# A change to a kernel

A Trainium2 kernel in raw Bass. Each change is traced through the code before it is run; then its result is given, and at the end why.

## The inputs

From the reference program:

~~~python
kernel_name = 'mk_decoder_postln_d2_seqx_r4_55ddc0'
~~~

The reference program's inputs, by name, type and shape:

~~~text
x: float32 [2, 1024, 256]
ctx_1024: float32 [2, 64, 256]
fside_BxSxS2_0: float32 [2, 1024, 64]
L0_attn_w_in: float32 [768, 256]
L0_attn_b_in: float32 [768]
L0_attn_conv_w: float32 [768, 3]
L0_attn_conv_b: float32 [768]
L0_attn_w1: float32 [64, 33]
L0_attn_b1: float32 [64]
L0_attn_w2: float32 [512, 64]
L0_attn_b2: float32 [512]
L0_attn_filt_bias: float32 [2, 256]
L0_attn_filt_decay: float32 [2, 256]
L0_attn_w_out: float32 [256, 256]
L0_attn_b_out: float32 [256]
L0_xattn_Wq: float32 [256, 256]
L0_xattn_bq: float32 [256]
L0_xattn_Wk: float32 [256, 256]
L0_xattn_bk: float32 [256]
L0_ffn_slot_init: float32 [64, 256]
L0_ffn_w1: float32 [512, 128]
L0_ffn_b1: float32 [128]
L0_ffn_w2: float32 [128, 64]
L0_ffn_b2: float32 [64]
L0_ffn_tau: float32 [1]
L0_ffn_Wih: float32 [768, 256]
L0_ffn_Whh: float32 [768, 256]
L0_ffn_bih: float32 [768]
L0_ffn_bhh: float32 [768]
L0_ffn_wq: float32 [256, 64]
L0_ffn_bq: float32 [64]
L0_ffn_wk: float32 [256, 64]
L0_ffn_bk: float32 [64]
L0_ffn_wv: float32 [256, 256]
L0_ffn_bv: float32 [256]
L0_ffn_ln_g: float32 [256]
L0_ffn_ln_b: float32 [256]
L0_ffn_wvp: float32 [256, 256]
L0_ffn_bvp: float32 [256]
L0_ffn_wo: float32 [256, 256]
L0_ffn_bo: float32 [256]
L1_attn_in_proj_w: float32 [768, 256]
L1_attn_in_proj_b: float32 [768]
L1_attn_out_proj_w: float32 [256, 256]
L1_attn_out_proj_b: float32 [256]
L1_xattn_Wq: float32 [256, 256]
L1_xattn_bq: float32 [256]
L1_xattn_Wk: float32 [256, 256]
L1_xattn_bk: float32 [256]
L1_xattn_Wv: float32 [256, 256]
L1_xattn_bv: float32 [256]
L1_xattn_beta_risk: float32 []
L1_xattn_beta_prio: float32 []
L1_xattn_beta_impl: float32 []
L1_ffn_gate_weight: float32 [32, 256]
L1_ffn_e_score_correction_bias: float32 [32]
L1_ffn_experts_gate_up: float32 [32, 256, 256]
L1_ffn_experts_down: float32 [32, 256, 128]
L1_ffn_shared_gate_w: float32 [256, 256]
L1_ffn_shared_up_w: float32 [256, 256]
L1_ffn_shared_down_w: float32 [256, 256]
~~~

## The kernel

This version passes the check below. Parts that the changes do not touch are left out, as marked.

~~~python
from contextlib import ExitStack
import math
import numpy as np
import concourse.bass as bass
from concourse import mybir
F32 = mybir.dt.float32
F32R = mybir.dt.float32r
ALU = mybir.AluOpType
ACT = mybir.ActivationFunctionType
AX = mybir.AxisListType
B, L, D = 2, 1024, 256
TOK = B * L
P = 128
TILES = TOK // P
UNITS = TILES // 2
GROUPS = TILES // 4
KD = D // P
BANK = 512
BLOCKS = L // P
# ... lines 20 to 25 left out
ALL_E = EXPERTS + SHARED
# ... lines 27 to 48 left out
    def chain(self, ins):
        self.mark(ins)
        self.wait()
# ... lines 52 to 85 left out
def cross_weights(nc, d, m, scope, layer):
# ... lines 87 to 95 left out
    sb = lambda n, shape: scope.enter_context(nc.sbuf_tensor(f"x{layer}_{n}", shape, F32))
# ... lines 97 to 138 left out
def slot_weights(nc, d, m, scope):
    R = B * SLOTS
# ... lines 141 to 168 left out
def load_table(a, m, function):
    at = m.tables_loaded = m.tables_loaded + 1
    a.activation(m.unread[:, at:at + 1], m.eps[:, 0:1], function)
def norm_state(nc, m, scope, tag):
    s = Record()
    s.st = scope.enter_context(nc.sbuf_tensor(f"{tag}_st", [P, 2, 2, 6], F32))
    s.mv = scope.enter_context(nc.sbuf_tensor(f"{tag}_mv", [P, UNITS, 2, 2], F32))
    s.std = scope.enter_context(nc.sbuf_tensor(f"{tag}_std", [P, UNITS, 2], F32))
    s.rstd = scope.enter_context(nc.sbuf_tensor(f"{tag}_rstd", [P, UNITS, 2], F32))
    s.shift = scope.enter_context(nc.sbuf_tensor(f"{tag}_shift", [P, UNITS, 2], F32))
    s.out_done, s.summed, s.stats, s.root, s.scaled, s.normed_first, s.normed_second, s.turned, s.xt_done = (
        new_semaphore(nc, m, f"{tag}_{n}") for n in
        ("out_done", "summed", "stats", "root", "scaled", "normed_first", "normed_second", "turned", "xt_done"))
    return s
def norm_sum(v, dve, m, s, u, bank, first=lambda: None):
    x = m.X[:, 2 * u:2 * u + 2, :]
    if bank is not None:
        v.wait_ge(s.out_done, u + 1)
        first()
        v.tensor_tensor(x, m.PS[:, bank, :].rearrange("p (i d) -> p i d", i=2), x, ALU.add).then_inc(s.summed, 1)
        v.wait_ge(s.summed, u + 1)
    for i in range(2):
        dve.mark(v.bn_stats(s.st[:, u % 2, i, :], m.X[:, 2 * u + i, :]))
    dve.wait()
    for i in range(2):
        v.bn_aggr(s.mv[:, u, i, :], s.st[:, u % 2, i, :]).then_inc(s.stats, 1)
def norm_root(a, m, s, u):
    a.wait_ge(s.stats, 2 * u + 2)
    a.activation(s.std[:, u, :], s.mv[:, u, :, 1], ACT.Sqrt, bias=m.eps[:, 0:1]).then_inc(s.root, 1)
def norm_scale(v, dve, s, u):
    v.wait_ge(s.root, u + 1)
    dve.chain(v.reciprocal(s.rstd[:, u, :], s.std[:, u, :]))
    v.scalar_tensor_tensor(s.shift[:, u, :], s.mv[:, u, :, 0], -1.0, s.rstd[:, u, :],
                           ALU.mult, ALU.mult).then_inc(s.scaled, 1)
def norm_first(v, m, s, u):
    v.wait_ge(s.scaled, u + 1)
    x = m.X[:, 2 * u, :]
    v.tensor_scalar(x, x, s.rstd[:, u, 0:1], s.shift[:, u, 0:1], ALU.mult, ALU.add).then_inc(s.normed_first, 1)
def norm_second(a, m, s, u):
    a.wait_ge(s.scaled, u + 1)
    x = m.X[:, 2 * u + 1, :]
    a.activation(x, x, ACT.Identity, bias=s.shift[:, u, 1:2], scale=s.rstd[:, u, 1:2]).then_inc(s.normed_second, 1)
def wait_normed(eng, s, units):
    eng.wait_ge(s.normed_first, units)
    eng.wait_ge(s.normed_second, units)
# ... lines 214 to 239 left out
def convolution_state(nc, m, scope):
    cv = Record()
    sb = lambda n, shape: scope.enter_context(nc.sbuf_tensor(f"cv_{n}", shape, F32))
# ... lines 243 to 328 left out
def hyena_prepare(nc, d, m):
# ... lines 330 to 336 left out
    with ExitStack() as scope:
        sem = lambda n: new_semaphore(nc, m, f"pj_{n}")
        sb = lambda n, shape: scope.enter_context(nc.sbuf_tensor(f"pj_{n}", shape, F32))
        W, padded, taps = sb("w", [P, KD, 3 * D]), sb("padded", [P, 2, B, L + 2]), sb("taps", [P, 2, B, L])
        pe, w1, w2 = sb("pe", [EMB, L]), sb("w1", [EMB, 64]), sb("w2", [65, 2 * D])
        negt, rate, shift = sb("negt", [P, BLOCKS]), sb("rate", [P, 2 * D]), sb("shift", [P, 2 * D])
# ... lines 343 to 356 left out
        with nc.Block(no_gpsimd_drain=True) as block:
            @block.sync
            def _(sp):
# ... lines 360 to 367 left out
                sp.dma_start(shift[:, :], rows_of(d["hy_fbias"])).then_inc(out_loaded, 16)
# ... lines 369 to 372 left out
            def _(pool):
# ... lines 374 to 379 left out
                pool.tensor_tensor(H[:, :, :], H[:, :, :], shift[:, :].unsqueeze(1).to_broadcast([P, BLOCKS, 2 * D]),
# ... lines 381 to 431 left out
            def _(a):
                def decays(first):
                    for i in range(first, first + 4):
# ... lines 435 to 521 left out
def hyena_convolve(nc, d, m):
# ... lines 523 to 534 left out
    with ExitStack() as scope:
        sem = lambda n: new_semaphore(nc, m, f"cv_{n}")
        sb = lambda n, shape: scope.enter_context(nc.sbuf_tensor(f"cv_{n}", shape, F32))
# ... lines 538 to 542 left out
        kept, products, joined, inverses, held, sums, combined, started, scaled, pool_added, added, pool_updated = (
            sem(n) for n in ("kept", "products", "joined", "inverses", "held", "sums", "combined", "started", "scaled",
                             "pool_added", "added", "pool_updated"))
        def combine(eng, k, which):
            eng.wait_ge(sums, 8 * (k + 1))
            if k:
                eng.wait_ge(added, PER_ORDER * (k // 2) + len(SECONDS) * (k % 2))
                eng.wait_ge(started, len(FIRSTS) * ((k + 1) // 2))
                if k > 1:
                    eng.wait_ge(scaled, 4 * (k // 2))
# ... lines 553 to 561 left out
        with nc.Block(no_gpsimd_drain=True) as block:
# ... lines 563 to 608 left out
            def _(a):
# ... lines 610 to 625 left out
                def scale_last(o):
                    a.wait_ge(combined, 16 * o + 16)
                    for n, (block_, g, factor) in enumerate(theirs(FIRSTS) + theirs(SECONDS)):
                        a.activation(T[:, 0, n, :], G[g], ACT.Copy, scale=factor(1)).then_inc(scaled, 1)
# ... lines 630 to 636 left out
                for o in range(ORDERS):
                    if o:
                        a.wait_ge(scaled, 4 * o)
# ... lines 640 to 648 left out
            def _(pool):
# ... lines 650 to 664 left out
                for o in range(ORDERS):
# ... lines 666 to 679 left out
                    for n in range(4):
                        block_ = Y[:, POOL_UPDATES[n % 2], :]
                        pool.wait_ge(scaled, 4 * o + n + 1)
# ... lines 683 to 754 left out
def hyena_out(nc, d, m):
    banks = (4, 5)
    with ExitStack() as scope:
# ... lines 758 to 762 left out
        with nc.Block(no_gpsimd_drain=True) as block:
# ... lines 764 to 812 left out
            def _(a):
                for u in range(UNITS + 3):
# ... lines 815 to 821 left out
                    if 2 <= u <= UNITS + 1:
                        norm_second(a, m, s, u - 2)
# ... lines 824 to 830 left out
            def _(v):
                dve = Steps(v, step)
                for u in range(UNITS + 1):
                    if u < UNITS:
                        v.wait_ge(biased, u + 1)
                        norm_sum(v, dve, m, s, u, u % 4)
                    if u >= 1:
                        norm_scale(v, dve, s, u - 1)
                        norm_first(v, m, s, u - 1)
def cross_attend(nc, d, m, layer):
# ... lines 841 to 843 left out
    with ExitStack() as scope:
        sem = lambda n: new_semaphore(nc, m, f"{tag}_{n}")
        sb = lambda n, shape: scope.enter_context(nc.sbuf_tensor(f"{tag}_{n}", shape, F32))
# ... lines 847 to 859 left out
        with nc.Block(no_gpsimd_drain=True) as block:
# ... lines 861 to 938 left out
            def _(a):
# ... lines 940 to 945 left out
                load_table(a, m, ACT.Sqrt)
                for g in range(GROUPS + 2):
# ... lines 948 to 956 left out
                    if 1 <= g <= GROUPS:
                        for u in (2 * g - 2, 2 * g - 1):
                            norm_root(a, m, s, u)
                        for u in (2 * g - 2, 2 * g - 1):
                            norm_second(a, m, s, u)
# ... lines 962 to 966 left out
            def _(v):
# ... lines 968 to 974 left out
                def shift(g):
# ... lines 976 to 987 left out
                def weigh(g):
# ... lines 989 to 991 left out
                    dve.chain(v.reciprocal(den[:, g, :], den[:, g, :]))
                    v.tensor_tensor(W[:, 4 * g:4 * g + 4, b * KEYS:(b + 1) * KEYS], sg,
                                    den[:, g, :].unsqueeze(2).to_broadcast([P, 4, KEYS]), ALU.mult).then_inc(weighted, 1)
                for g in range(GROUPS):
                    shift(g)
# ... lines 997 to 999 left out
                for g in range(GROUPS):
                    for u in (2 * g, 2 * g + 1):
                        norm_sum(v, dve, m, s, u, 3 + u % 3)
                    if g + 2 < GROUPS:
                        weigh(g + 2)
                    for u in (2 * g, 2 * g + 1):
                        norm_scale(v, dve, s, u)
                    for u in (2 * g, 2 * g + 1):
                        norm_first(v, m, s, u)
# ... lines 1009 to 1015 left out
def slot_route(nc, d, m):
    with ExitStack() as scope:
        sem = lambda n: new_semaphore(nc, m, f"sr_{n}")
        sb = lambda n, shape: scope.enter_context(nc.sbuf_tensor(f"sr_{n}", shape, F32))
# ... lines 1020 to 1028 left out
        with nc.Block(no_gpsimd_drain=True) as block:
# ... lines 1030 to 1036 left out
            def _(t):
# ... lines 1038 to 1060 left out
                def collect(g):
# ... lines 1062 to 1069 left out
                    for i in range(4 * g, 4 * g + 4):
                        first, last = i == 0, i == TILES - 1
                        t.matmul(m.PS[:, 6, 0:D], m.AL[:, i, :], m.X[:, i, :], start=first, stop=last)
                        t.matmul(m.PS[:, 7, 0:1], m.AL[:, i, :], m.ones[:, 0:1], start=first, stop=last)
# ... lines 1074 to 1081 left out
            def _(a):
# ... lines 1083 to 1089 left out
                load_table(a, m, ACT.Gelu)
# ... lines 1091 to 1104 left out
            def _(v):
# ... lines 1106 to 1111 left out
                v.reciprocal(tau[:, :], tau[:, :]).then_inc(tau_step, 1)
                v.wait_ge(tau_step, 3)
                def pick(g):
# ... lines 1115 to 1131 left out
                    dve.chain(v.reciprocal(den[:, q, :], den[:, q, :]))
# ... lines 1133 to 1139 left out
def slot_update(nc, d, m):
    R = B * SLOTS
    with ExitStack() as scope:
        sem = lambda n: new_semaphore(nc, m, f"su_{n}")
        sb = lambda n, shape: scope.enter_context(nc.sbuf_tensor(f"su_{n}", shape, F32))
# ... lines 1145 to 1150 left out
        AB, ABT, y, st, mv, std = sb("ab", [P, R]), sb("abT", [P, R]), sb("y", [P, D]), sb("st", [P, 6]), sb("mv", [P, 2]), sb("std", [P, 1])
        yT, sv, svT = sb("yT", [P, KD, R]), sb("sv", [P, D]), sb("svT", [P, KD, R])
        step, zeroed, bo_added = sem("step"), sem("zeroed"), sem("bo_added")
        names = ("si", "si_turned", "siT", "gates", "rz_in", "rz", "cell_in", "cell", "new", "new_turned", "newT", "qkv",
                 "qk", "val", "scores", "top", "exps", "ab", "ab_turned", "abT", "comm", "stats", "root", "y",
                 "y_turned", "yT", "values", "sv", "sv_turned", "svT", "out")
        made = {n: sem(n) for n in names}
        with nc.Block(no_gpsimd_drain=True) as block:
# ... lines 1159 to 1217 left out
            def _(a):
# ... lines 1219 to 1226 left out
                load_table(a, m, ACT.Exp)
# ... lines 1228 to 1236 left out
                a.activation(std[:, :], mv[:, 1:2], ACT.Sqrt, bias=m.eps[:, 0:1]).then_inc(made["root"], 1)
# ... lines 1238 to 1240 left out
            def _(v):
# ... lines 1242 to 1244 left out
                dve.chain(v.reciprocal(den[:, :], den[:, :]))
# ... lines 1246 to 1266 left out
                dve.chain(v.reciprocal(sm[:, :], sm[:, :]))
# ... lines 1268 to 1274 left out
                v.bn_aggr(mv[:, :], st[:, :]).then_inc(made["stats"], 1)
                v.wait_ge(made["root"], 1)
                dve.chain(v.reciprocal(std[:, :], std[:, :]))
                v.wait_ge(made["stats"], 1)
                dve.chain(v.tensor_scalar(y[:, :], y[:, :], mv[:, 0:1], std[:, 0:1], ALU.subtract, ALU.mult))
# ... lines 1280 to 1313 left out
def norm_scalar_step(a, m, s, u, banks):
    if u < UNITS:
        norm_root(a, m, s, u)
    if 1 <= u <= UNITS:
        norm_second(a, m, s, u - 1)
# ... lines 1319 to 1323 left out
def norm_vector_side(v, dve, m, s):
    for u in range(UNITS + 1):
        if u < UNITS:
            norm_sum(v, dve, m, s, u, u % 4)
        if u >= 1:
            norm_scale(v, dve, s, u - 1)
            norm_first(v, m, s, u - 1)
def axis_attend(nc, d, m):
    J = TILES // B
    with ExitStack() as outer:
        OT = outer.enter_context(nc.sbuf_tensor("OT", [P, KD, TOK], F32))
        with ExitStack() as scope:
            sem = lambda n: new_semaphore(nc, m, f"aa_{n}")
            sb = lambda n, shape: scope.enter_context(nc.sbuf_tensor(f"aa_{n}", shape, F32))
# ... lines 1338 to 1346 left out
            with nc.Block(no_gpsimd_drain=True) as block:
# ... lines 1348 to 1412 left out
                def _(v):
# ... lines 1414 to 1434 left out
                    def weigh(j):
# ... lines 1436 to 1438 left out
                        dve.chain(v.reciprocal(den[:, q, :, :], den[:, q, :, :]))
# ... lines 1440 to 1458 left out
def axis_out(nc, d, m, OT):
    banks = (4, 5)
    with ExitStack() as scope:
# ... lines 1462 to 1466 left out
        with nc.Block(no_gpsimd_drain=True) as block:
# ... lines 1468 to 1502 left out
                        copy_folded(a, m, 7)
            @block.vector
            def _(v):
                dve = Steps(v, step)
                for u in range(UNITS + 1):
                    if u < UNITS:
                        v.wait_ge(biased, u + 1)
                        norm_sum(v, dve, m, s, u, u % 4)
                    if u >= 1:
                        norm_scale(v, dve, s, u - 1)
                        norm_first(v, m, s, u - 1)
def expert_weights(nc, m, mem):
    sb = lambda n, shape, dt=F32: mem.enter_context(nc.sbuf_tensor(n, shape, dt))
    m.XS = [sb(f"XT_{z}", [P, KD, TOK], F32R) for z in ("high", "low")]
    m.GU, m.DN = [sb(f"gu{h}", [P, KD, 2 * P]) for h in range(2)], [sb(f"dn{h}", [P, D]) for h in range(2)]
    m.GUS = [[sb(f"gu{h}{z}", [P, KD, 2 * P], F32R) for z in ("high", "low")] for h in range(2)]
    m.DNS = [[sb(f"dn{h}{z}", [P, D], F32R) for z in ("high", "low")] for h in range(2)]
    m.gate, m.score = sb("gate", [P, KD, EXPERTS]), sb("score", [P, TILES, EXPERTS])
    m.w_loaded, m.w_high, m.w_split = ([new_semaphore(nc, m, f"w_{n}{h}") for h in range(2)] for n in ("loaded", "high", "split"))
    m.gate_loaded, m.logits, m.x_high, m.x_low, m.scored = (
        new_semaphore(nc, m, n) for n in ("gate_loaded", "logits", "x_high", "x_low", "scored"))
def load_expert(sp, d, m, it, h):
    sp.dma_start(m.GU[h][:, :, :], d["guT"][2 * it + h].rearrange("(k p) n -> p k n", p=P)).then_inc(m.w_loaded[h], 16)
    sp.dma_start(m.DN[h][:, :], d["dnT"][2 * it + h]).then_inc(m.w_loaded[h], 16)
def weights_high(a, m, it, h):
    a.wait_ge(m.w_loaded[h], it * 32 + 32)
    for dst, src in ((m.GUS[h][0], m.GU[h]), (m.DNS[h][0], m.DN[h])):
        a.activation(dst[:], src[:], ACT.Copy).then_inc(m.w_high[h], 1)
def weights_low(pool, m, it, h):
    pool.wait_ge(m.w_high[h], 2 * it + 2)
    for dst, src in ((m.GUS[h], m.GU[h]), (m.DNS[h], m.DN[h])):
        pool.tensor_tensor(dst[1][:], src[:], dst[0][:].bitcast(F32), ALU.subtract).then_inc(m.w_split[h], 1)
def x_high(a, m, g):
    part = slice(g * BANK, (g + 1) * BANK)
    a.activation(m.XS[0][:, :, part], m.XT[:, :, part], ACT.Copy).then_inc(m.x_high, 1)
def x_low(pool, m, g):
    part = slice(g * BANK, (g + 1) * BANK)
    pool.wait_ge(m.x_high, g + 1)
    pool.tensor_tensor(m.XS[1][:, :, part], m.XT[:, :, part], m.XS[0][:, :, part].bitcast(F32),
                       ALU.subtract).then_inc(m.x_low, 1)
def gate_logits(t, m, g, bank):
    for i in range(4 * g, 4 * g + 4):
        for k in range(KD):
            ins = t.matmul(m.PS[:, bank, i * EXPERTS:(i + 1) * EXPERTS], m.XT[:, k, i * P:(i + 1) * P], m.gate[:, k, :],
                           start=k == 0, stop=k == KD - 1)
    ins.then_inc(m.logits, 1)
def experts(nc, d, m):
    ROUNDS = ALL_E // 2
    UPR = 2 * GROUPS
    GS = EXPERTS // GROUPS_E
    PARTS = ((0, 0), (0, 1), (1, 0))
    out = d["out"].rearrange("(i p) d -> p i d", p=P)
    with ExitStack() as scope:
        sem = lambda n: new_semaphore(nc, m, f"ex_{n}")
        sb = lambda n, shape, dt=F32: scope.enter_context(nc.sbuf_tensor(f"ex_{n}", shape, dt))
        C = sb("c", [P, TILES, EXPERTS])
        SI, H = sb("si", [P, 2, BANK]), sb("h", [P, 2, BANK])
        HS = [sb(f"h{z}", [P, 2, BANK], F32R) for z in ("high", "low")]
        ebias, biased_score = sb("ebias", [P, EXPERTS]), sb("biased", [P, TILES, EXPERTS])
        group, group_rest, group_top = sb("group", [P, TILES, 12]), sb("group_rest", [P, TILES, 12]), sb("group_top", [P, TILES, 8])
        masked, rest, top, den = sb("masked", [P, TILES, EXPERTS + 2]), sb("rest", [P, TILES, EXPERTS + 2]), sb("top", [P, TILES, 8]), sb("den", [P, TILES])
        s = norm_state(nc, m, scope, "ln")
        gu_done, silu_done, prod_done, high_done, h_done, down_done, acc_done = (
            sem(n) for n in ("gu", "silu", "prod", "high", "h", "down", "acc"))
        loaded, step, stored = sem("loaded"), sem("step"), sem("stored")
        with nc.Block(no_gpsimd_drain=True) as block:
            @block.sync
            def _(sp):
                sp.dma_start(ebias[:, :], rows_of(d["e_bias"])).then_inc(loaded, 16)
                with sp.Fori(1, ROUNDS) as it:
                    for h in range(2):
                        sp.wait_ge(m.w_split[h], 2 * it)
                        load_expert(sp, d, m, it, h)
                for u in range(0, UNITS, 2):
                    wait_normed(sp, s, u + 2)
                    sp.dma_start(out[:, 2 * u:2 * u + 4, :], m.X[:, 2 * u:2 * u + 4, :]).then_inc(stored, 16)
                sp.wait_ge(stored, 16 * UNITS // 2)
            @block.gpsimd
            def _(pool):
                x_low(pool, m, GROUPS - 1)
# ... lines 1583 to 1588 stand in the diff
                    h, g = divmod(u, GROUPS)
                    if g == 0:
                        t.wait_ge(m.w_split[h], 2 * it + 2)
                    if not first:
                        t.wait_ge(prod_done, it * UPR + (u - 1))
                    for part in range(2):
                        for k in range(KD):
                            for n, (w, x) in enumerate(PARTS):
                                ins = t.matmul(m.PS[:, 2 * part + u % 2, :], m.GUS[h][w][:, k, part * P:(part + 1) * P],
                                               m.XS[x][:, k, g * BANK:(g + 1) * BANK],
                                               start=k == 0 and n == 0, stop=k == KD - 1 and n == 2)
                    ins.then_inc(gu_done, 1)
                def down(it, u):
                    h = u // GROUPS
                    n = it * UPR + u
                    t.wait_ge(h_done, n + 1)
                    t.wait_ge(acc_done, n + 1)
                    for i in range(4):
                        for z, (a_, w) in enumerate(PARTS):
                            ins = t.matmul(m.PS[:, 4 + 2 * (u % 2) + i // 2, (i % 2) * D:(i % 2 + 1) * D],
                                           HS[a_][:, u % 2, i * P:(i + 1) * P], m.DNS[h][w][:, :], start=z == 0, stop=z == 2)
                    ins.then_inc(down_done, 1)
                def unit(it, u, ahead=True):
                    if u + 2 < UPR:
                        gate_up(it, u + 2)
                    elif ahead:
                        gate_up(it + 1, u + 2 - UPR)
                    down(it, u)
                t.wait_ge(m.x_low, GROUPS - 1)
                gate_up(0, 0, first=True)
                gate_up(0, 1, first=True)
                t.wait_ge(m.x_low, GROUPS)
                with t.Fori(0, ROUNDS - 1) as it:
                    for u in range(UPR):
                        unit(it, u)
                for u in range(UPR):
                    unit(ROUNDS - 1, u, ahead=False)
            @block.scalar
            def _(a):
                def silu(it, u):
                    a.wait_ge(gu_done, it * UPR + (u + 1))
                    a.activation(SI[:, u % 2, :], m.PS[:, u % 2, :], ACT.Silu).then_inc(silu_done, 1)
                def high(it, u):
                    a.wait_ge(prod_done, it * UPR + (u + 1))
                    a.activation(HS[0][:, u % 2, :], H[:, u % 2, :], ACT.Copy).then_inc(high_done, 1)
                def next_weights(it, h):
                    a.wait_ge(down_done, it * UPR - (UPR - GROUPS * (h + 1)))
                    weights_high(a, m, it, h)
                def turn(it, first=False, last=False):
                    for u in range(UPR):
                        if u + 1 < UPR:
# ... lines 1640 to 1647 stand in the diff
                        if u == GROUPS and not last:
                            next_weights(it + 1, 0)
                silu(0, 0)
                turn(0, first=True)
                with a.Fori(1, ROUNDS - 1) as it:
                    turn(it)
                turn(ROUNDS - 1, last=True)
                for u in range(UNITS + 1):
                    if u < UNITS:
                        norm_root(a, m, s, u)
                    if u >= 1:
                        norm_second(a, m, s, u - 1)
            @block.vector
            def _(v):
                dve = Steps(v, step)
                def product(it, u):
                    v.wait_ge(silu_done, it * UPR + (u + 1))
                    v.tensor_tensor(H[:, u % 2, :], m.PS[:, 2 + u % 2, :], SI[:, u % 2, :], ALU.mult).then_inc(prod_done, 1)
                def low(it, u):
                    v.wait_ge(high_done, it * UPR + (u + 1))
                    v.tensor_tensor(HS[1][:, u % 2, :], H[:, u % 2, :], HS[0][:, u % 2, :].bitcast(F32),
                                    ALU.subtract).then_inc(h_done, 1)
                def accumulate(it, u, half, shared=False):
                    h, g = divmod(u, GROUPS)
                    if half == 0:
                        v.wait_ge(down_done, it * UPR + (u + 1))
                    for i in (2 * half, 2 * half + 1):
                        x = m.X[:, 4 * g + i, :]
                        y = m.PS[:, 4 + 2 * (u % 2) + i // 2, (i % 2) * D:(i % 2 + 1) * D]
                        if shared:
                            ins = v.tensor_tensor(x, y, x, ALU.add)
                        else:
                            ins = v.scalar_tensor_tensor(x, y, C[:, 4 * g + i, bass.ds(it * 2 + (h - SHARED), 1)], x,
                                                         ALU.mult, ALU.add)
                    if half == 1:
                        ins.then_inc(acc_done, 1)
                def unit(it, u, shared=False, last=False):
                    nxt = (it, u + 1) if u + 1 < UPR else (it + 1, 0)
                    more = u + 1 < UPR or not last
                    if more:
                        product(*nxt)
                    accumulate(it, u, 0, shared)
                    if more:
                        low(*nxt)
                    accumulate(it, u, 1, shared)
                grouped = lambda x: x.rearrange("p i (g e) -> p i g e", g=GROUPS_E)
                def route(n):
                    if n == 0:
                        dve.chain(v.tensor_tensor(biased_score[:, :, :], m.score[:, :, :],
                                                  ebias[:, :].unsqueeze(1).to_broadcast([P, TILES, EXPERTS]), ALU.add))
                        dve.chain(v.tensor_reduce(group[:, :, 0:GROUPS_E], grouped(biased_score[:, :, :]), AX.X, ALU.max))
                        for i in range(TILES):
                            dve.mark(v.max(group_top[:, i, :], group[:, i, 0:GROUPS_E]))
                        dve.wait()
                    elif n == 1:
                        dve.chain(v.memset(group_top[:, :, TOP_GROUPS:8], LOW))
                        for i in range(TILES):
                            dve.mark(v.match_replace(group_rest[:, i, :], group_top[:, i, :], group[:, i, :], HIGH))
                        dve.wait()
                    elif n == 2:
                        dve.chain(v.tensor_tensor(group_rest[:, :, :], group_rest[:, :, :], group[:, :, :], ALU.not_equal))
                        dve.chain(v.tensor_tensor(grouped(masked[:, :, 0:EXPERTS]), grouped(biased_score[:, :, :]),
                                                  group_rest[:, :, 0:GROUPS_E].unsqueeze(3).to_broadcast([P, TILES, GROUPS_E, GS]),
                                                  ALU.mult))
                        dve.chain(v.tensor_scalar(masked[:, :, 0:EXPERTS], masked[:, :, 0:EXPERTS], 0.0, None, ALU.add))
                    elif n == 3:
                        for i in range(TILES):
                            dve.mark(v.max(top[:, i, :], masked[:, i, 0:EXPERTS]))
                        dve.wait()
                    elif n == 4:
                        dve.chain(v.memset(top[:, :, TOP_E:8], LOW))
                        for i in range(TILES):
                            dve.mark(v.match_replace(rest[:, i, :], top[:, i, :], masked[:, i, :], HIGH))
                        dve.wait()
                    elif n == 5:
                        dve.chain(v.tensor_tensor(rest[:, :, 0:EXPERTS], rest[:, :, 0:EXPERTS], masked[:, :, 0:EXPERTS], ALU.not_equal))
                        dve.chain(v.tensor_tensor(m.score[:, :, :], m.score[:, :, :], rest[:, :, 0:EXPERTS], ALU.mult))
                        dve.chain(v.tensor_reduce(den[:, :], m.score[:, :, :], AX.X, ALU.add))
                    elif n == 6:
                        dve.chain(v.tensor_scalar(den[:, :], den[:, :], 1e-20, None, ALU.add))
                        dve.chain(v.reciprocal(den[:, :], den[:, :]))
# ... lines 1729 to 1734 stand in the diff
                product(0, 0)
                low(0, 0)
                v.wait_ge(loaded, 16)
                for u in range(UPR):
                    unit(0, u, shared=True)
                    route(u)
                with v.Fori(1, ROUNDS - 1) as it:
                    for u in range(UPR):
# ... lines 1743 to 1757 stand in the diff
        m.semaphores = []
        sb = lambda n, shape: mem.enter_context(nc.sbuf_tensor(n, shape, F32))
        m.X, m.XT = sb("X", [P, TILES, D]), sb("XT", [P, KD, TOK])
        m.ident, m.cols, m.eps, m.ones = sb("ident", [P, P]), sb("cols", [P, NCOLS]), sb("eps", [P, 1]), sb("ones", [P, P])
        m.unread, m.tables_loaded = sb("unread", [P, 8]), -1
        m.PS = mem.enter_context(nc.psum_tensor("PS", [P, 8, BANK], F32))
        m.FW, m.IV = sb("FW", [P, CLASSES, 3, P]), sb("IV", [P, CLASSES, 3, P])
        with ExitStack() as hyena:
            m.transforms_loaded = new_semaphore(nc, m, "transforms_loaded")
            m.x_loaded = [new_semaphore(nc, m, f"x_loaded{g}") for g in range(GROUPS)]
            m.V = hyena.enter_context(nc.sbuf_tensor("V", [P, 3, BLOCKS, B * D], F32))
            m.H = m.X[:, :, :].rearrange("p i d -> p (i d)").rearrange("p (a n) -> p a n", n=BANK)
            hyena_out_weights(nc, d, m, hyena)
            with ExitStack() as convolution:
                m.cv = convolution_state(nc, m, convolution)
                hyena_prepare(nc, d, m)
                hyena_convolve(nc, d, m)
            cross_weights(nc, d, m, hyena, 0)
            hyena_out(nc, d, m)
            slot_weights(nc, d, m, hyena)
            cross_attend(nc, d, m, 0)
            axis_weights(nc, d, m)
            slot_mixer(nc, d, m)
        end_layer(nc, m)
        cross_weights(nc, d, m, mem, 1)
        axis_attend(nc, d, m)
        expert_weights(nc, m, mem)
        cross_attend(nc, d, m, 1)
        experts(nc, d, m)
def constants():
    f4 = np.float32
    t = np.arange(L, dtype=f4) / f4(L - 1)
    bands = np.arange(EMB, dtype=f4)
    arg = ((t[:, None] * bands[None, :]).astype(f4) * f4(FREQ)).astype(f4)
    peT = np.sin(arg.astype(np.float64)).astype(f4).T
    negt = -t.reshape(BLOCKS, P).T
    p, r, c = np.arange(P)[:, None, None], np.arange(P)[None, None, :], np.arange(CLASSES)[None, :, None]
    turn = (p * (2 * (c + 16 * r) + 1)) % (4 * L) * (np.pi / (2 * L))
    forward = np.stack([np.cos(turn), np.sin(turn), -np.sin(turn)], axis=2)
    inverse = np.ascontiguousarray(forward.transpose(3, 1, 2, 0)) / (L * L)
    return {"peT": peT, "negt": negt, "forward": forward, "inverse": inverse, "ident": np.eye(P)}
def expert_gates(g):
    own = g["L1_ffn_experts_gate_up"].transpose(0, 2, 1)
    gate, up = (g[f"L1_ffn_shared_{n}_w"].reshape(SHARED, P, D) for n in ("gate", "up"))
    return np.concatenate([np.concatenate([gate, up], axis=1).transpose(0, 2, 1), own])
def expert_downs(g):
    own = g["L1_ffn_experts_down"].transpose(0, 2, 1)
    return np.concatenate([g["L1_ffn_shared_down_w"].T.reshape(SHARED, P, D), own])
def kernel(**inputs):
    import concourse.bacc as bacc
    from concourse.bass_utils import run_bass_kernel_spmd
    g = {k: np.asarray(v) for k, v in inputs.items()}
    cols = np.zeros((P, NCOLS), np.float32)
    for name, source in (("b_in", "L0_attn_b_in"), ("conv_b", "L0_attn_conv_b"), ("hy_b1", "L0_attn_b1"),
                         ("x0_bq", "L0_xattn_bq"), ("x0_bk", "L0_xattn_bk"), ("f_b1", "L0_ffn_b1"),
                         ("f_bq", "L0_ffn_bq"), ("f_bk", "L0_ffn_bk"), ("x1_bq", "L1_xattn_bq"), ("x1_bk", "L1_xattn_bk")):
        at, n = COLS[name]
        part = g[source].reshape(n, -1).T
        cols[:part.shape[0], at:at + n] = part
    at, n = COLS["conv_w"]
    cols[:, at:at + n] = g["L0_attn_conv_w"].reshape(6, P, 3).transpose(1, 0, 2).reshape(P, 18)
    x = g["x"].reshape(TOK, D)
    arrays = {
        "x": x, "xT": x.T, "cols": cols,
        "hy_w_inT": g["L0_attn_w_in"].T, "hy_w1T": g["L0_attn_w1"].T, "hy_w2T": g["L0_attn_w2"].T,
        "hy_b2": g["L0_attn_b2"], "hy_decay": g["L0_attn_filt_decay"].reshape(-1),
        "hy_fbias": g["L0_attn_filt_bias"].reshape(-1), "hy_w_outT": g["L0_attn_w_out"].T, "hy_b_out": g["L0_attn_b_out"],
        "ctx": g["ctx_1024"].reshape(B * KEYS, D), "ctxT": g["ctx_1024"].reshape(B * KEYS, D).T,
        "wkT0": g["L0_xattn_Wk"].T, "wq0": g["L0_xattn_Wq"], "wkT1": g["L1_xattn_Wk"].T, "wq1": g["L1_xattn_Wq"],
        "wvT": g["L1_xattn_Wv"].T, "bv": g["L1_xattn_bv"], "table": g["fside_BxSxS2_0"].reshape(TOK, KEYS),
        "betas": np.stack([g[f"L1_xattn_beta_{n}"].reshape(()) for n in ("risk", "prio", "impl")]),
        "slots2": np.tile(g["L0_ffn_slot_init"], (B, 1)), "slotsT2": np.tile(g["L0_ffn_slot_init"], (B, 1)).T,
        "f_wihT": g["L0_ffn_Wih"].T, "f_whhT": g["L0_ffn_Whh"].T,
        **{f"f_{n}": g[f"L0_ffn_{n}"] for n in ("w1", "w2", "b2", "tau", "bih", "bhh", "wq", "wk", "wv", "bv",
                                                "ln_g", "ln_b", "wvp", "bvp", "wo", "bo")},
        "a_inT": g["L1_attn_in_proj_w"].T, "a_in_b": g["L1_attn_in_proj_b"],
        "a_outT": g["L1_attn_out_proj_w"].T, "a_out_b": g["L1_attn_out_proj_b"],
        "gateT": g["L1_ffn_gate_weight"].T, "e_bias": g["L1_ffn_e_score_correction_bias"],
        "guT": expert_gates(g), "dnT": expert_downs(g),
        **constants(),
# ... lines 1838 to 1847 left out
~~~

## The check

Each version is built for the chip and then run in the instruction-level simulator with its race detector on. The run must end, and the outputs must be finite and agree with the reference within bounds. A version can fail by a data race, a semaphore race, a deadlock, NaN or inf, wrong values, a read of memory that it has not written, or a refusal by the build. The simulator fills memory that was never written with NaN and refuses most reads of bytes that still belong to an earlier tile.

## Change 1, to the kernel above

~~~diff
--- before.py
+++ after.py
@@ -1583,6 +1583,8 @@
                 with pool.Fori(1, ROUNDS) as it:
                     for h in range(2):
                         weights_low(pool, m, it, h)
+                for u in range(UNITS - 2):
+                    norm_first(pool, m, s, u)
             @block.tensor
             def _(t):
                 def gate_up(it, u, first=False):
@@ -1640,8 +1642,6 @@
                             silu(it, u + 1)
                         elif not last:
                             silu(it + 1, 0)
-                        else:
-                            load_table(a, m, ACT.Sqrt)
                         high(it, u)
                         if u == 0 and not first:
                             next_weights(it, 1)
@@ -1729,6 +1729,15 @@
                         dve.chain(v.tensor_scalar(den[:, :], den[:, :], 2.5, None, ALU.mult))
                         dve.chain(v.tensor_tensor(C[:, :, :], m.score[:, :, :],
                                                   den[:, :].unsqueeze(2).to_broadcast([P, TILES, EXPERTS]), ALU.mult))
+                def norm_group(g):
+                    v.wait_ge(acc_done, ROUNDS * UPR - GROUPS + g + 3)
+                    for u in (2 * g, 2 * g + 1):
+                        norm_sum(v, dve, m, s, u, None)
+                def scale_units(first, end):
+                    v.wait_ge(s.root, end)
+                    dve.chain(v.reciprocal(s.rstd[:, first:end, :], s.std[:, first:end, :]))
+                    v.scalar_tensor_tensor(s.shift[:, first:end, :], s.mv[:, first:end, :, 0], -1.0, s.rstd[:, first:end, :],
+                                           ALU.mult, ALU.mult).then_inc(s.scaled, end - first)
                 v.sem_inc(acc_done, 2)
                 dve.mark(v.memset(group[:, :, GROUPS_E:12], LOW))
                 dve.mark(v.memset(masked[:, :, EXPERTS:EXPERTS + 2], LOW))
@@ -1743,15 +1752,18 @@
                         unit(it, u)
                 for u in range(UPR):
                     unit(ROUNDS - 1, u, last=True)
-                    if u >= GROUPS:
-                        g = u - GROUPS
-                        v.wait_ge(acc_done, ROUNDS * UPR - UPR + u + 3)
-                        for n in (2 * g, 2 * g + 1):
-                            norm_sum(v, dve, m, s, n, None)
-                    if u >= UPR - 2:
-                        for n in range(0, UNITS - 2) if u == UPR - 2 else (UNITS - 2, UNITS - 1):
-                            norm_scale(v, dve, s, n)
-                            norm_first(v, m, s, n)
+                    if u == GROUPS:
+                        norm_group(0)
+                    if u == UPR - 2:
+                        norm_group(1)
+                        norm_group(2)
+                    if u == UPR - 1:
+                        norm_group(3)
+                scale_units(0, UNITS - 2)
+                scale_units(UNITS - 2, UNITS)
+                v.wait_ge(s.normed_first, UNITS - 2)
+                for u in (UNITS - 2, UNITS - 1):
+                    norm_first(v, m, s, u)
 def build(nc, d):
     with ExitStack() as mem:
         m = Record()
~~~

### Trace

1. Hunks in the order of the diff.
 - GpSimd block: after the `weights_low` loop, `norm_first(pool, m, s, u)` is added for u = 0..5 (UNITS = 8). It touches even tiles 2u of `m.X`, `s.rstd`, `s.shift`, `s.scaled`, `s.normed_first`.
 - Scalar block, `turn`: the `else: load_table(a, m, ACT.Sqrt)` arm is removed. It touches one column of `m.unread`.
 - Vector block, new helpers: `norm_group(g)` waits on `acc_done` and calls `norm_sum` for two units. `scale_units(first, end)` waits on `s.root`, writes slices of `s.rstd` and `s.shift`, and adds end - first to `s.scaled`.
 - Vector block, tail: `norm_group` at u = 4, 6, 6, 7 of the last round, then `scale_units(0, 6)`, `scale_units(6, 8)`, a wait for `s.normed_first` at 6, and `norm_first(v, ...)` for units 6 and 7.

2. Numbers: TOK = 2048, TILES = 16, UNITS = 8, GROUPS = 4, UPR = 2 * GROUPS = 8. ROUNDS is ALL_E // 2, whose value is in left-out lines; it enters symbolically only.

3. First hunk, legality. Does Pool accept `v.tensor_scalar(x, x, s.rstd[:, u, 0:1], s.shift[:, u, 0:1], ALU.mult, ALU.add)`? All operands are in SBUF, so the PSUM prohibition is not touched. The Trainium skill does not list this op with pointer scalars for GpSimd either way; an elementwise op with a per-partition scalar is plausible there. Each core works on its own 16 partitions and the scalars are per partition, so no core reads another's output. The wait `v.wait_ge(s.scaled, u + 1)` stands before each one. This leaves a small doubt about the build and no data race.

4. Second hunk. The removed line wrote `m.unread`, a scratch column, to bring the Sqrt table in early. Does any wait depend on it? `load_table` carries no `then_inc`, so no semaphore goes with it. The ScalarE page says a pass of the compiler back end puts a load before each activation that needs one, so the later `ACT.Sqrt` gets its table. With the arm gone, u = 7 of the last turn simply issues no silu, and then `high(it, u)`. It costs time only.

5. `norm_group` counts. `v.sem_inc(acc_done, 2)` starts the count at 2, and each unit adds 1. After unit(ROUNDS-1, u) has finished, the count is 2 + (ROUNDS-1)*8 + u + 1 = ROUNDS*8 - 8 + u + 3.
 The new wait is ROUNDS*8 - 4 + g + 3, which is that count for u = 4 + g.
 g = 0 is called after u = 4; g = 1 and 2 after u = 6, whose units 5 and 6 are issued by then; g = 3 after u = 7. Each wait is reachable by increments already issued on the same queue, so these do not block. Group g covers tiles 4g..4g+3, which are units 2g and 2g+1: a match with `m.X[:, 4 * g + i, :]`.

6. Statistics scratch. Are `s.st` slots overwritten too early when groups 1 and 2 run back to back? Units 2, 3, 4, 5 use slots 0, 1, 0, 1. `bn_aggr` of unit 2 reads slot 0; then `bn_stats` of unit 3 is marked and `dve.wait()` passes only after it, and VectorE is strict FIFO, so unit 2's reads precede unit 4's writes. `s.stats` gets 2 per unit, 16 in total, and `norm_root` waits for 2u + 2. Those counts agree.

7. `scale_units(0, 6)`: who brings `s.root` to 6? The lines are
 `v.wait_ge(s.root, end)` with end = 6, and the only increments of `s.root` are in `norm_root`: `...ACT.Sqrt, bias=m.eps[:, 0:1]).then_inc(s.root, 1)`, called in the Scalar block. That block's tail is printed and is not in the diff:
 `for u in range(UNITS + 1):` / `if u < UNITS: norm_root(a, m, s, u)` / `if u >= 1: norm_second(a, m, s, u - 1)`.
 Can the Scalar queue issue six roots before it needs anything of the Vector engine? Run by hand:
 - u = 0: `a.wait_ge(s.stats, 2)` passes once group 0 is aggregated; `s.root` = 1. No `norm_second`.
 - u = 1: `a.wait_ge(s.stats, 4)` passes; `s.root` = 2. Then `norm_second(a, m, s, 0)` opens with `a.wait_ge(s.scaled, 1)`.
 - u = 2: its `norm_root` stands behind that wait on the same in-order queue.

8. Who can raise `s.scaled` to 1? In the new version `norm_scale` is no longer called in `experts`. The only increment is `.then_inc(s.scaled, end - first)` on the second instruction of `scale_units`, which follows `v.wait_ge(s.root, 6)`. The Scalar queue holds `s.root` at 2 until `s.scaled` is 1; the Vector queue holds `s.scaled` at 0 until `s.root` is 6. That is a closed cycle, independent of timing.

9. Could another increment break it? `s` is made in `experts` by `norm_state(nc, m, scope, "ln")`, with its own semaphores. Pool's `norm_first` only increments `normed_first`, and itself waits for `s.scaled` at 1. The sync queue waits in `wait_normed` for 2 units. The old text avoided this cycle because it called `norm_scale` per unit, waiting for root n + 1 and adding 1 to `s.scaled` each time, which let the Scalar loop step on.

10. The remaining places, briefly. `v.wait_ge(s.normed_first, UNITS - 2)` orders Pool's six increments before Vector's two, so values 7 and 8 come only from Vector. `scale_units` chains the reciprocal before its reader; `s.mv` was waited for through root. The increment of 6 on one compute instruction meets the Trainium skill's main page, which states compute semaphores increment by 1; whether a builder refuses a larger value is not shown.

11. Weighing. The certain fault is the cycle of steps 7 and 8, met on every schedule: Scalar waits for `s.scaled` >= 1, Vector for `s.root` >= 6, with Pool and Sync waiting behind them. The uncertain ones are a refusal of the Pool op or of the large increment. No unordered access is reached before the stop. The forecast is a run that never ends, with `s.root` stuck at 2.

Verdict before the run: it deadlocks (chance of passing: 2 in 100).

### Result

The version deadlocked.

~~~text
DeadlockException: Deadlock detected!
simulate(): machine quiescent with 24 timeline(s) still parked — deadlock:
  core 0 I-4304: parked on SemWait { wait: SyncWait { sync_type: semaphore, id: 166, ant_name: Some("ln_normed_first"), wait_mode: sem_ge_imm, wait_value: Some(2), wait_reg: None }, receive_overhead_ns: 0 }
  core 0 I-4338: parked on SemWait { wait: SyncWait { sync_type: semaphore, id: 165, ant_name: Some("ln_scaled"), wait_mode: sem_ge_imm, wait_value: Some(1), wait_reg: None }, receive_overhead_ns: 35 }
  core 0 I-4986: parked on SemWait { wait: SyncWait { sync_type: semaphore, id: 165, ant_name: Some("ln_scaled"), wait_mode: sem_ge_imm, wait_value: Some(1), wait_reg: None }, receive_overhead_ns: 8 }
[cut]
~~~

## Trying a fix

Steps 7 and 8 found this cycle: two printed timelines wait for ln_scaled at 1, likely Scalar and Pool; Sync waits for ln_normed_first at 2. The Vector line is cut. Issuing every root before any norm_second lets s.root reach 6 and keeps the batched scaling.

~~~diff
--- before.py
+++ after.py
@@ -1653,9 +1653,8 @@
                     turn(it)
                 turn(ROUNDS - 1, last=True)
-                for u in range(UNITS + 1):
-                    if u < UNITS:
-                        norm_root(a, m, s, u)
-                    if u >= 1:
-                        norm_second(a, m, s, u - 1)
+                for u in range(UNITS):
+                    norm_root(a, m, s, u)
+                for u in range(UNITS):
+                    norm_second(a, m, s, u)
             @block.vector
             def _(v):
~~~

All 16 increments of s.stats are issued before scale_units(0, 6), so the eight roots need nothing from it. Then s.scaled goes to 6 and 8, which frees Pool, Scalar and Vector in turn. The tiles and columns stay disjoint. What remains is risk that the deadlock hid: Pool's tensor_scalar, increments above 1, and the order of normed_first across Pool and Vector. The printed waits cover that order, so a pass is likely. Chance of passing: 88 in 100.

The patched version passed the check.

The run confirms that the tail now ends with correct outputs, and that Pool's `tensor_scalar` and the increments of 6 and 2 pass the check; the patched version was not run on a chip. The patch cures the fault and keeps the whole change. It adds more order than the cycle asks for: `norm_second` of units 0 to 5 now stands behind the roots of both units 6 and 7, while six roots before the first `norm_second` would already let `scale_units(0, 6)` pass. No other printed place needs the mend.

## Why change 1 failed

The rule comes from the code: a wait holds everything later on its in-order queue, so a batched step may wait only for what its partner can issue without the batch's result. Before the change `norm_scale` protected the alternating Scalar tail: it waited for `u + 1` roots and added 1 per unit. The cycle is in the program's semaphores, so a chip would hang as well (not run).

The trace in hindsight. The forecast of a deadlock was right, and by the real cause. Steps 7 and 8 decided it, and step 9 closed off any other increment. Step 3's doubt about `tensor_scalar` on Pool, and step 10's about an increment of 6 on a compute instruction, are settled for the check: the failing version was built, and the patched version keeps both and passes. On a chip both are not run. Step 2 left ROUNDS symbolic because its value rests on left-out lines, which the cycle does not need.

To carry over. When per-unit semaphore steps are batched on one engine, run the partner engine's loop by hand and check that it can issue the whole batch before its first wait on the batch's result.
